# A change to a kernel

A Trainium2 kernel in Tile. Each change is traced through the code before it is run; then its result is given, and at the end why.

## The inputs

From the reference program:

~~~python
kernel_name = 'mk_adj_resnorm_d4_adj_256_c5a1b3'
~~~

The reference program's inputs, by name, type and shape:

~~~text
x: float32 [3327, 256]
adj: float32 [3327, 3327]
L0_gnn_W: float32 [256, 512]
L1_gnn_gcn_w: float32 [256, 256]
L1_gnn_gcn_b: float32 [256]
L1_gnn_ln_g: float32 [256]
L1_gnn_ln_b: float32 [256]
L1_gnn_w_in: float32 [256, 1024]
L1_gnn_conv_w: float32 [512, 4]
L1_gnn_conv_b: float32 [512]
L1_gnn_w_xp: float32 [512, 48]
L1_gnn_w_dt: float32 [16, 512]
L1_gnn_b_dt: float32 [512]
L1_gnn_A_log: float32 [512, 16]
L1_gnn_D_skip: float32 [512]
L1_gnn_w_out: float32 [512, 256]
L2_gnn_W: float32 [256, 256]
L2_gnn_attn_src: float32 [1, 256]
L2_gnn_attn_dst: float32 [1, 256]
L3_gnn_W1: float32 [64, 256]
L3_gnn_W2: float32 [64, 64]
L3_gnn_W3: float32 [64, 256]
L3_gnn_U1: float32 [2, 256, 256]
L3_gnn_U2: float32 [2, 256, 256]
L3_gnn_ln_g: float32 [256]
L3_gnn_ln_b: float32 [256]
~~~

## The kernel

This version passes the check below. Parts that the changes do not touch are left out, as marked.

~~~python
import math
from contextlib import ExitStack, nullcontext
import concourse.bass as bass
import concourse.tile as tile
from concourse import mybir
from concourse.masks import make_identity
from concourse._compat import with_exitstack
F32 = mybir.dt.float32
BF16 = mybir.dt.bfloat16
I32 = mybir.dt.int32
AF = mybir.ActivationFunctionType
ALU = mybir.AluOpType
AX = mybir.AxisListType
PSUM = bass.MemoryType.PSUM
DRAM = bass.MemoryType.DRAM
P = 128
D = 256
EPS = 1e-5
JH = 13
J0 = 4
JC = 9
JM = 3
TILE = 122
AHEAD = 96
SPLIT = 54
WC = 512
DI = 512
NG = DI // P
DS = 16
DTR = 16
DA = 64
BIG = 40.0
TOP_P = 0.9
NEG = -1e30
SEG = 128
RP0, RPT = 6, 6
UNDER = 24.0
HUGE = 1e38
J3 = 5
# ... lines 40 to 45 stand in the diff
    nc = tc.nc
    nt = -(-n // P)
    npad = nt * P
    nh = nt // 2
    consts = ctx.enter_context(tc.tile_pool(name="consts", bufs=1))
    keep = ctx.enter_context(tc.tile_pool(name="keep", bufs=1))
    small = ctx.enter_context(tc.tile_pool(name="small", bufs=4))
    ident = consts.tile([P, P], F32, name="ident")
    make_identity(nc, ident)
    eps_t = consts.tile([P, 1], F32, name="eps_t")
    nc.vector.memset(eps_t, EPS)
    rdeg = consts.tile([P, nt], F32, name="rdeg")
    X = keep.tile([P, nt, D], F32, name="X")
    F = keep.tile([P, nt, D + 1], F32, name="F")
# ... lines 60 to 71 left out
        nc.scalar.activation(std, var, AF.Sqrt, bias=eps_t)
# ... lines 73 to 85 left out
    def transposed(pool, psum, src, name):
        pt = psum.tile([P, D // P, P], F32, name="ps")
# ... lines 88 to 93 left out
        pa = psum.tile([P, 2, WC], F32, name="acc")
        own, mix = pa[:, 0, :], pa[:, 1, :]
        p1, p2, p5 = (own[:, k * (HD + 1):(k + 1) * (HD + 1)] for k in range(3))
        p3, p4, p6, p7 = (mix[:, k * HD:(k + 1) * HD] for k in range(4))
        for j0 in range(0, nh, JS):
            m = min(JS, nh - j0)
            at = atp.tile([P, 2, 2, JS, P], F32, name="at")
            for r in range(2):
                nc.sync.dma_start(at[:, r, :, :m, :], a["adjT"][2 * i + r].rearrange("p (h j) r -> p h j r", h=2)[:, :, j0:j0 + m, :])
            cb = cmb.tile([P, 3, JS, P], F32, name="cb")
# ... lines 104 to 119 left out
        acc = psum.tile([P, D], F32, name="acc")
        for j0 in range(0, nt, 4):
            m = min(4, nt - j0)
            pt = psum.tile([P, 4, P], F32, name="ps")
            for j in range(m):
                nc.tensor.transpose(pt[:, j, :], w[:, (j0 + j) * P:(j0 + j + 1) * P], ident)
            wt = pool.tile([P, 4, P], F32, name="wt", bufs=3)
# ... lines 127 to 131 left out
    wkq = [keep.tile([P, 2, 2 * DA], F32, name=f"wkq{h}") for h in range(2)]
# ... lines 133 to 138 left out
            pt = psum.tile([DA, P], F32, name="ps")
# ... lines 140 to 142 left out
            pw = psum.tile([P, DA], F32, name="ps")
# ... lines 144 to 146 left out
    with tc.tile_pool(name="l1b", bufs=1) as wpool, tc.tile_pool(name="l1at", bufs=2) as l1at:
        X0 = F[:, :, :D]
        with tc.tile_pool(name="l0", bufs=1) as pool, tc.tile_pool(name="l0w", bufs=2) as work, \
                tc.tile_pool(name="l0at", bufs=3) as atp, tc.tile_pool(name="l0c", bufs=2) as cmb, \
                tc.tile_pool(name="l0p", bufs=2, space=PSUM) as psum:
            xa = pool.tile([P, nt, D + 1], F32, name="xa")
# ... lines 153 to 163 left out
                    xt = work.tile([P, D // P, J0 * P], F32, name="xt")
# ... lines 165 to 206 left out
        with tc.tile_pool(name="l1aw", bufs=1) as cwork, tc.tile_pool(name="l1c", bufs=2) as ch, \
                tc.tile_pool(name="l1t", bufs=4) as tmp, tc.tile_pool(name="l1s", bufs=2) as work, \
                tc.tile_pool(name="l1y", bufs=1, space=PSUM) as ypsum, \
                tc.tile_pool(name="l1p", bufs=1, space=PSUM) as psum, \
                tc.tile_pool(name="l1a", bufs=2, space=PSUM) as apsum, \
                tc.tile_pool(name="l1d", bufs=1, space=DRAM) as l1d, \
                tc.tile_pool(name="l1q", bufs=1, space=PSUM) as cpsum:
# ... lines 214 to 221 left out
            rest, part = scratch()[:rows3, 0, :D], wpool.tile([rows3, D], BF16, name="part")
# ... lines 223 to 276 left out
                def __init__(self, engine):
                    self.engine = engine
                def __getattr__(self, name):
                    op = getattr(self.engine, name)
                    if not pinned:
                        return op
                    return lambda *x, **k: tc.keep_in_program_order(op(*x, **k))
# ... lines 284 to 300 left out
                    return psum.tile([P, WC], F32, name="ps")
                banks[c].append(banks[c].pop(0))
                x = banks[c][-1]
                return psum.tile([P, WC], F32, name="ps") if x == "ps" else ypsum.tile([P, DI], F32, name=x)
# ... lines 305 to 319 left out
                        cb = cpsum.tile([P, DI], F32, name="cb")
# ... lines 321 to 324 left out
                            at = l1at.tile([P, JC, P], F32, name="at")
# ... lines 326 to 353 left out
                    def turn(it=it, h=h):
                        c = next(x for x in range(nch) if it * P < ends[x])
                        i = it * P - starts[c]
                        if i == 0:
                            hTs[c] = ch.tile([P, D // P, WC], F32, name="hT", bufs=3)
                        pt = psum.tile([P, WC], F32, name="ps")
                        for k in range(2):
                            ten.transpose(pt[:, k * P:(k + 1) * P], h[:, k * P:(k + 1) * P], ident)
                        for k in range(2):
                            act.activation(hTs[c][:, k, i:i + P], pt[:, k * P:(k + 1) * P], AF.Identity,
                                                 scale=g1[:, k:k + 1], bias=b1[:, k:k + 1])
# ... lines 365 to 427 left out
                po = cpsum.tile([P, WC], F32, name="cb")
# ... lines 429 to 444 left out
                def __init__(self, c):
                    self.c, self.w = c, ends[c] - starts[c]
# ... lines 447 to 498 left out
                def finish(self):
                    c, w, e1 = self.c, self.w, self.e1
                    vec.tensor_sub(e1, e1, self.e)
                    vec.scalar_tensor_tensor(e1, self.v, 0.0, e1, op0=ALU.max, op1=ALU.add)
                    du = ch.tile([P, NG, WC], F32, name="du", bufs=1)[:, :, :w]
                    vec.tensor_mul(du, e1, us[c])
                    xs[c] = e1, du
# ... lines 506 to 513 left out
                ps = psum.tile([P, DI], F32, name="ps")
# ... lines 515 to 568 left out
                po = psum.tile([P, WC], F32, name="ps")[:, :D]
# ... lines 570 to 609 left out
            for k, (c, s) in enumerate(states):
# ... lines 611 to 703 left out
                part = min(q, max(0, SPLIT - 4 * m - duty(c, s) // 2)) if len(uses) > 1 else q
# ... lines 705 to 717 left out
            for i in range(m):
# ... lines 719 to 722 left out
                measured(mv, X[:, it, :])
# ... lines 724 to 726 left out
                act.activation(X[:, it, :], X[:, it, :], AF.Identity, scale=rs, bias=nb)
                ready = it + 1
                while valued < ready:
                    values(True)
            values(True)
    half = nt // 2 * P
    nseg = npad // SEG
    with tc.tile_pool(name="l3", bufs=1) as pool, tc.tile_pool(name="l3d", bufs=1, space=DRAM) as dram:
        kT = [pool.tile([2 * DA, half], F32, name=f"kT{p}") for p in range(2)]
        qd = [dram.tile([nt, 2 * DA, P], F32, name=f"qd{p}") for p in range(2)]
        mhalf = pool.tile([P, 1], F32, name="mhalf")
        nc.vector.memset(mhalf, -0.5)
# ... lines 739 to 748 stand in the diff
            nc.scalar.copy(q[query, :], ps[query, :])
            for x in (0, DA):
                nc.sync.dma_start(qd[p][it, x:x + DA, :], q[query, :])
        xf0 = F[:, nt - 1, :D]
        q0 = F[:, nt - 2, :P]
        def spread_first(acc, at_tile):
            for j0 in range(0, nt, JH):
                m = min(JH, nt - j0)
                at = at_tile()
                nc.sync.dma_start(at[:, :m, :], a["adjT"][0][:, j0:j0 + m, :])
                for j in range(m):
                    x = nc.tensor.matmul(acc, at[:, j, :], X[:, j0 + j, :],
                                         start=(j0 + j == 0), stop=(j0 + j == nt - 1))
                    if j0 + j == nt - 8:
                        yield x
            nc.gpsimd.tensor_scalar(xf0, X[:, 0, :], rdeg[:, 0:1], None, op0=ALU.mult)
            nc.vector.scalar_tensor_tensor(xf0, acc, rdeg[:, 0:1], xf0, op0=ALU.mult, op1=ALU.add)
            nc.sync.dma_start(q0, qd[0][0])
        def layer2_any():
            with tc.tile_pool(name="l2", bufs=1) as pool, tc.tile_pool(name="l2w", bufs=2) as work, \
                    tc.tile_pool(name="l2p", bufs=3, space=PSUM) as psum:
# ... lines 770 to 775 left out
                for it in range(nt):
                    xt = transposed(work, psum, X[:, it, :], "xt")
                    po = psum.tile([P, D], F32, name="acc")
# ... lines 779 to 781 left out
                    for k, v in enumerate((asr, ads)):
                        scr = work.tile([P, D], F32, name="scr")
                        nc.vector.scalar_tensor_tensor(scr, H[:, it, :], 1.0, v, op0=ALU.mult, op1=ALU.mult,
                                                       accum_out=col[:, it, k:k + 1])
                for j0 in range(0, nt, 4):
                    m = min(4, nt - j0)
                    pt = psum.tile([P, 4, P], F32, name="ps")
# ... lines 789 to 801 left out
                    neg = small.tile([P, 1], F32, name="neg")
# ... lines 803 to 823 left out
                    key_and_query(work, psum.tile([P, P], F32, name="ps"), 0, it, xt)
                halves = iter(ats)
                for _ in spread_first(psum.tile([P, D], F32, name="acc"), lambda: next(halves)):
                    pass
        with tc.tile_pool(name="l2c", bufs=1) as cpool:
# ... lines 829 to 832 left out
            with tc.tile_pool(name="l2a", bufs=1) as wpool, \
# ... lines 834 to 840 left out
                    pt = psum.tile([P, 4, P], F32, name="ps")
# ... lines 842 to 858 left out
                pm = psum.tile([2, P], F32, name="ps")
# ... lines 860 to 864 left out
                ps = psum.tile([1, 1], F32, name="ps")
# ... lines 866 to 874 left out
            def layer2():
                with tc.tile_pool(name="l2", bufs=1) as pool, tc.tile_pool(name="l2w", bufs=2) as work, \
                        tc.tile_pool(name="l2at", bufs=4) as atp, \
                        tc.tile_pool(name="l2p", bufs=3, space=PSUM) as psum:
                    def project(it):
                        xt = transposed(work, psum, X[:, it, :], "xt")
                        key_and_query(work, psum.tile([P, P], F32, name="ps"), 0, it, xt)
                    for it in range(nt):
                        acc = psum.tile([P, D + 1], F32, name="acc")
                        for j0 in range(0, nt, JH):
                            m = min(JH, nt - j0)
                            if it:
                                at = atp.tile([P, JH, P], F32, name="at")
                                nc.sync.dma_start(at[:, :m, :], a["adjT"][it][:, j0:j0 + m, :])
                            else:
                                at = ats[j0 // JH]
# ... lines 891 to 906 left out
                        nc.vector.tensor_add(o, o, X[:, it, :])
# ... lines 908 to 911 left out
                        nc.gpsimd.tensor_scalar(X[:, it, :], o, mv[:, 0:1], rs, op0=ALU.subtract, op1=ALU.mult)
                    spread = spread_first(psum.tile([P, D + 1], F32, name="acc")[:, :D],
                                          lambda: atp.tile([P, JH, P], F32, name="at"))
                    with tc.issue_after(next(spread).ins):
                        project(nt - 1)
                    for _ in spread:
                        pass
            with tc.If(nc.values_load(fit[0:1, 0:1]) > 0) as small_scores:
# ... lines 920 to 926 stand in the diff
        for k, x in enumerate((-0.5, -1.0, 0.3, 1.5)):
            nc.vector.memset(factors[:, k:k + 1], x)
        ones = pool.tile([P, 8 * max(RP0, RPT)], F32, name="ones")
        nc.vector.memset(ones, 1.0)
        count = pool.tile([P, 8], F32, name="count")
# ... lines 932 to 934 left out
        if npad > n:
            nc.vector.reduce_sum(valid, ident[:, P - (npad - n):], axis=AX.X)
# ... lines 937 to 939 left out
        Y = F[:, :, :D]
        G = pool.tile([P, nt, D], F32, name="G")
        tots, vs, kepts = ([pool.tile([P, nt], F32, name=f"{x}{p}") for p in range(2)] for x in ("tot", "v", "kept"))
        here = tc.keep_in_program_order
        def in_order(op):
            return lambda *x, **k: tc.keep_in_program_order(op(*x, **k))
        def scores(work, psum, p, q, e):
            copy = in_order(nc.scalar.copy) if p else nc.scalar.copy
            if npad > n:
                nc.gpsimd.memset(e[:, n:], NEG)
            halves = e.rearrange("p (h c) -> p h c", h=2)
# ... lines 951 to 962 stand in the diff
                    copy(halves[:, :, c0:c0 + ws[0]], pl[:, :, :ws[0]])
                else:
# ... lines 965 to 970 stand in the diff
                m = min(J3, nt - j0)
                at = atp.tile([P, J3, P], F32, name="at")
                nc.sync.dma_start(at[:, :m, :], a["adjT"][it][:, j0:j0 + m, :])
                for j in range(m):
                    nc.tensor.matmul(acc, at[:, j, :], rhs[:, j0 + j, :],
                                     start=(j0 + j == 0), stop=(j0 + j == nt - 1))
                    if (j0 + j) % each == each - 1 or j0 + j == nt - 1:
                        yield None
            yield acc
        def diffused(work, atp, psum, p, it, out, each=J3):
            rd = rdeg[:, it:it + 1]
            t = work.tile([P, D], F32, name="t")
            nc.gpsimd.tensor_scalar(t, (Y if p else X)[:, it, :], rd, None, op0=ALU.mult)
            if p:
                s = work.tile([P, D], F32, name="s")
                nc.sync.dma_start(s, sd[it])
                nc.gpsimd.tensor_tensor(t, t, s, op=ALU.add)
            for acc in aggregated(atp, psum, it, Y if p else X, each):
                if acc is None:
                    yield
            d = work.tile([P, D], F32, name="xf", bufs=DL + 3)
            nc.vector.scalar_tensor_tensor(d, acc, rd, t, op0=ALU.mult, op1=ALU.add)
            out.append(d)
        def attended(work, psum, e, rhs, tp=2, copy=nc.scalar.copy):
            acc = psum.tile([P, D], F32, name="acc")
            for j0 in range(0, nt, 4):
                m = min(4, nt - j0)
                pt = psum.tile([P, 4, P], F32, name="tp", bufs=tp)
                for j in range(m):
                    nc.tensor.transpose(pt[:, j, :], e[:, (j0 + j) * P:(j0 + j + 1) * P], ident)
                wt = work.tile([P, 4, P], F32, name="wt", bufs=3)
                copy(wt[:, :m, :], pt[:, :m, :])
                for j in range(m):
                    nc.tensor.matmul(acc, wt[:, j, :], rhs[:, j0 + j, :],
                                     start=(j0 + j == 0), stop=(j0 + j == nt - 1))
                yield None
            yield acc
        def last_of(steps):
            *_, x = steps
# ... lines 1010 to 1016 stand in the diff
            top = work.tile([P, 8 * rounds], F32, name="top")
# ... lines 1018 to 1052 stand in the diff
            def t(name):
                return t1(sm, name)
# ... lines 1055 to 1061 stand in the diff
            here(nc.scalar.activation(e, e, AF.Exp, bias=neg[:, 1:2], accum_out=total))
            yield
            lim = t("lim")
            nc.gpsimd.tensor_scalar(lim, total, -TOP_P, None, op0=ALU.mult)
            c1 = t("c1")
            nc.vector.reciprocal(c1, root)
            nc.vector.tensor_mul(c1, c1, total)
# ... lines 1069 to 1071 left out
            yield
            here(nc.scalar.activation(junk, e, AF.Relu, bias=nc1, accum_out=f1))
            yield
            here(nc.scalar.activation(junk, e, AF.Sign, bias=c1, scale=-1.0, accum_out=sg))
            yield
            nc.vector.tensor_scalar(k1, sg, -0.5, npad / 2, op0=ALU.mult, op1=ALU.add)
# ... lines 1078 to 1095 left out
            s, dm, ends, same = t("s"), t("dm"), t1(sm, "ends", 2), t("same")
# ... lines 1097 to 1101 left out
            here(nc.scalar.activation(junk, e, AF.Relu, bias=nc2, accum_out=f2))
            yield
            here(nc.scalar.activation(junk, e, AF.Sign, bias=c2, scale=-1.0, accum_out=sg))
            yield
            nc.vector.tensor_scalar(k2, sg, -0.5, npad / 2, op0=ALU.mult, op1=ALU.add)
            nc.vector.scalar_tensor_tensor(m2, k2, c2, f2, op0=ALU.mult, op1=ALU.add)
            nc.vector.reciprocal(s, s)
            nc.vector.tensor_sub(dm, m1, m2)
            nc.vector.tensor_mul(s, s, dm)
            nc.vector.tensor_scalar(s, s, ends[:, 0:1], ends[:, 1:2], op0=ALU.max, op1=ALU.min)
            nc.vector.reciprocal(s, s)
            c3 = t("c3")
            nc.vector.scalar_tensor_tensor(c3, c2, UNDER, m2, op0=ALU.mult, op1=ALU.add)
            nc.vector.tensor_scalar(c3, c3, lim, s, op0=ALU.add, op1=ALU.mult)
            nc.vector.scalar_tensor_tensor(c3, c3, c2, big, op0=ALU.add, op1=ALU.max)
            rest, base = t("rest"), t("base")
# ... lines 1118 to 1124 stand in the diff
                yield
                segment_tops(cand[:, h * half // SEG * 8:], z, half // SEG)
                yield
            nc.gpsimd.tensor_scalar(base, base, rest, total, op0=ALU.add, op1=ALU.subtract)
            nc.gpsimd.tensor_scalar(rest, big, 1.0, base, op0=ALU.is_lt, op1=ALU.mult)
            base = rest
            top = ranked(work, cand, RPT)
            cs = crossing(work, v, top, base, lim, ALU.subtract, ALU.is_le)
            yield
            r = t1(sm, "r", 2)
            nc.vector.tensor_add(cs, cs, top)
            nc.vector.tensor_scalar(top, top, v, None, op0=ALU.is_equal)
            nc.vector.scalar_tensor_tensor(cs, cs, lim, top, op0=ALU.is_le, op1=ALU.mult, accum_out=r[:, 1:])
            upper = cand[:, half // SEG * 8:]
            nc.vector.tensor_scalar(upper, upper, v, 0.0, op0=ALU.is_equal, op1=ALU.add, accum_out=r[:, :1])
            nc.vector.tensor_sub(r[:, :1], r[:, 1:], r[:, :1])
            drops = sm.tile([P, 2, 8], F32, name="drop")
            nc.vector.tensor_tensor(drops, count[:, None, :].to_broadcast([P, 2, 8]),
                                    r[:, :, None].to_broadcast([P, 2, 8]), op=ALU.is_ge)
            nc.vector.tensor_scalar(drops, drops, -HUGE, v, op0=ALU.mult, op1=ALU.add)
            sums = t1(sm, "sums", 2)
            for i, c in enumerate((0, half)):
                drop = drops[:, i, :]
                part = e[:, c:c + half]
                with tc.issue_after(bound[0].ins):
                    nc.vector.match_replace(part[:, ::-1], drop, part[:, ::-1], 0.0)
                if halves:
                    nc.vector.scalar_tensor_tensor(part, part, v, part, op0=ALU.is_ge, op1=ALU.mult,
                                                   accum_out=sums[:, i:i + 1])
            yield
            if halves:
                nc.vector.tensor_add(kept, sums[:, :1], sums[:, 1:])
            else:
                nc.vector.scalar_tensor_tensor(e, e, v, e, op0=ALU.is_ge, op1=ALU.mult, accum_out=kept)
# ... lines 1159 to 1194 stand in the diff
            h = work.tile([P, D], F32, name="h")
            nc.vector.scalar_tensor_tensor(h, acc, f, xf, op0=ALU.mult, op1=ALU.add)
            xb = work.tile([P, D], F32, name="t")
            nc.gpsimd.tensor_tensor(xb, X[:, it, :], b3, op=ALU.add)
            mv = small.tile([P, 2], F32, name="mv")
            stats(mv, h)
            rs = small.tile([P, 1], F32, name="rs")
            power(rs, mv)
            yield
            nc.gpsimd.tensor_scalar(h, h, mv[:, 0:1], rs, op0=ALU.subtract, op1=ALU.mult)
            nc.gpsimd.tensor_tensor(h, h, g3, op=ALU.mult)
            nc.gpsimd.tensor_tensor(h, h, xb, op=ALU.add)
            yield
            mv = small.tile([P, 2], F32, name="mv")
            stats(mv, h, here)
            rs = small.tile([P, 1], F32, name="rs")
            power(rs, mv)
            yield
            nb = small.tile([P, 1], F32, name="nb")
            nc.gpsimd.tensor_scalar(nb, mv[:, 0:1], rs, -1.0, op0=ALU.mult, op1=ALU.mult)
            here(nc.scalar.activation(h, h, AF.Identity, scale=rs, bias=nb))
            m = min(P, n - it * P)
            nc.sync.dma_start(out[it * P:it * P + m, :], h[:m, :])
            yield
        def unresolved(sm, psum, p):
            tol = 4e-6
            tot, v, kept = tots[p], vs[p], kepts[p]
            a, f1, f2 = (sm.tile([P, nt], F32, name=x, bufs=1) for x in ("fa", "f1", "f2"))
            nc.vector.scalar_tensor_tensor(a, tot, -TOP_P, kept, op0=ALU.mult, op1=ALU.add)
            nc.vector.scalar_tensor_tensor(f1, tot, tol, a, op0=ALU.mult, op1=ALU.add)
            nc.vector.tensor_scalar(f1, f1, 0.0, None, op0=ALU.is_ge)
            nc.vector.tensor_sub(a, a, v)
            nc.vector.scalar_tensor_tensor(f2, tot, -tol, a, op0=ALU.mult, op1=ALU.add)
# ... lines 1228 to 1234 stand in the diff
            nc.vector.reduce_sum(fl[:, nt:], pf, axis=AX.X)
            return fl
        def both(*parts):
# ... lines 1238 to 1245 stand in the diff
                    nc.sync.dma_start(q, qd[p][t])
                else:
                    q = q0
                es[t] = work.tile([P, npad], F32, name="e", bufs=4)
# ... lines 1250 to 1282 stand in the diff
                    def search(t):
                        if 0 <= t < nt:
# ... lines 1285 to 1295 stand in the diff
                        for _ in range(products * len(more)):
                            next(spread, None)
                        if pair:
                            next(logits, None)
                        next(values, None)
# ... lines 1301 to 1303 left out
                    next(result, None)
# ... lines 1305 to 1307 left out
                    next(logits, None)
                    next(result, None)
                    for _ in range(3 * len(more)):
# ... lines 1311 to 1313 left out
                    next(values, None)
                    search(i)
                    next(result, None)
                    slot(3, i + 1, True)
                    slot(3, i + 1, True)
                    for _ in result:
                        pass
                    both(logits)
                    search(i)
                    slot(5, i + 2)
                    search(i + 1)
                    search(i)
                    slot(5, i + 1)
                    slot(4, i + 1)
                    both(spread)
# ... lines 1329 to 1335 stand in the diff
            fi1 = pool.tile([1, nt + 1], I32, name="fi1")
            nc.vector.tensor_copy(fi0, fl0)
            nc.vector.tensor_scalar_add(fl, fl, fl0[:, nt:])
            nc.vector.tensor_copy(fi1, fl)
        def top_p(work, sm, pw, e, total):
            lim = limit(sm, total)
            junk = work.tile([P, n], BF16, name="junk", bufs=1)
            c, d, mass = (t1(sm, x) for x in ("c", "d", "mass"))
            nc.vector.memset(c, 2.0 ** -7)
            def over():
                nc.vector.scalar_tensor_tensor(junk, e, c, e, op0=ALU.is_ge, op1=ALU.mult, accum_out=mass)
            for step in (8, 4, 2, 1):
                over()
                hi, lo = (2.0 ** (step // 2), 2.0 ** -(step // 2)) if step > 1 else (1.0, 0.5)
                nc.vector.tensor_scalar(d, mass, lim, hi - lo, op0=ALU.is_ge, op1=ALU.mult)
# ... lines 1351 to 1368 left out
            kept = t1(sm, "kept")
            nc.vector.scalar_tensor_tensor(e, e, 1.0, r, op0=ALU.mult, op1=ALU.mult, accum_out=kept)
            return kept
        def again(p, it):
            with tc.tile_pool(name="l3w", bufs=2) as work, tc.tile_pool(name="l3s", bufs=1) as sm, \
                    tc.tile_pool(name="l3at", bufs=2) as atp, tc.tile_pool(name="l3p", bufs=2, space=PSUM) as psum:
# ... lines 1375 to 1403 left out
    nt = -(-n // P)
    npad = nt * P
# ... lines 1406 to 1451 left out
~~~

## The check

Each version is built for the chip and then run in the instruction-level simulator with its race detector on. The run must end, and the outputs must be finite and agree with the reference within bounds. A version can fail by a data race, a semaphore race, a deadlock, NaN or inf, wrong values, a read of memory that it has not written, or a refusal by the build. The simulator fills memory that was never written with NaN and refuses most reads of bytes that still belong to an earlier tile. Tile gives a tile its slot at its first write; tiles of one tag take their slots in the order in which the code first writes them, while other ready work may be reordered; a deadlock over slots is found when the kernel is built.

## Change 1, to the kernel above

~~~diff
--- before.py
+++ after.py
@@ -40,6 +40,7 @@
 DL = 1
 HD = D // 2
 JS = 5
+JQ = 2
 KC = 416
 @with_exitstack
 def gnn_kernel(ctx: ExitStack, tc: tile.TileContext, n: int, a: dict, out: bass.AP):
@@ -739,10 +740,20 @@
         def power(rs, mv):
             nc.gpsimd.tensor_scalar(rs, mv[:, 1:2], EPS, None, op0=ALU.add)
             nc.gpsimd.tensor_tensor(rs, rs, mhalf, op=ALU.pow)
+        fixed = False
+        class Fixed:
+            def __init__(self, engine):
+                self.engine = engine
+            def __getattr__(self, name):
+                op = getattr(self.engine, name)
+                if not fixed:
+                    return op
+                return lambda *x, **k: tc.keep_in_program_order(op(*x, **k))
+        tensor, vector = Fixed(nc.tensor), Fixed(nc.vector)
         def key_and_query(work, ps, p, it, xt):
             h, j = divmod(it * P, half)
             for k in range(2):
-                nc.tensor.matmul(ps, wkq[h][:, k, :], xt[:, k, :], start=(k == 0), stop=(k == 1))
+                tensor.matmul(ps, wkq[h][:, k, :], xt[:, k, :], start=(k == 0), stop=(k == 1))
             key, query = (slice(x * DA, (x + 1) * DA) for x in (h, 1 - h))
             nc.scalar.copy(kT[p][key, j:j + P], ps[key, :])
             q = work.tile([2 * DA, P], F32, name="q")
@@ -920,7 +931,7 @@
                 layer2()
             with small_scores.Else():
                 layer2_any()
-        sd = dram.tile([nt, P, D], F32, name="sd")
+        sd, gd = (dram.tile([nt, P, D], F32, name=x) for x in ("sd", "gd"))
         u1, u2 = (load(pool, x) for x in ("U1", "U2"))
         g3, b3 = (load_row(pool, x) for x in ("ln3_g", "ln3_b"))
         factors = pool.tile([P, 4], F32, name="factors")
@@ -951,12 +962,11 @@
             for c0 in range(0, half, KC):
                 pl = psum.tile([P, 2, 512], F32, name="sc", bufs=1)
                 ws = [min(KC, n - c0 - h * half) for h in range(2)]
-                with tc.high_priority() if not p else nullcontext():
-                    for h, w in enumerate(ws):
-                        k = slice(h * DA, (h + 1) * DA)
-                        mm = nc.tensor.matmul(pl[:, h, :w], q[k, :], kT[p][k, c0:c0 + w], start=True, stop=True)
-                        if p:
-                            here(mm)
+                for h, w in enumerate(ws):
+                    k = slice(h * DA, (h + 1) * DA)
+                    mm = tensor.matmul(pl[:, h, :w], q[k, :], kT[p][k, c0:c0 + w], start=True, stop=True)
+                    if p:
+                        here(mm)
                 if p:
                     yield
                 if ws[0] == ws[1]:
@@ -965,6 +975,105 @@
                     for h, w in enumerate(ws):
                         copy(halves[:, h, c0:c0 + w], pl[:, h, :w])
                 yield
+        def products(pa, y, w, b):
+            own, mix = pa[:, 0, :], pa[:, 1, :]
+            a11, a12, s1, a22, s2, s3, s4 = w
+            b11, b21, b22, t1, t2, t3, t4 = b
+            for k, (acc, x, v) in enumerate(((own[:, :HD], a11, b11), (own[:, HD:D], a12, b21), (own[:, D:D + HD], s1, t1),
+                                             (mix[:, :HD], s4, b22), (mix[:, HD:D], a22, t4),
+                                             (mix[:, D:D + HD], s2, t2), (mix[:, D + HD:], s3, t3))):
+                tensor.matmul(acc, x, v[:, y, :], start=(y == 0 and k in (0, 3)), stop=(y == nh - 1 and k in (2, 6)))
+        def combined(a11, a12, a21, a22, s2, s3, s4):
+            vector.tensor_sub(s3, a11, a21)
+            vector.tensor_add(a21, a21, a22)
+            vector.tensor_sub(s2, a21, a11)
+            vector.tensor_sub(s4, a12, s2)
+            return a11, a12, a21, a22, s2, s3, s4
+        def assembled(work, pa):
+            own, mix = pa[:, 0, :], pa[:, 1, :]
+            c = work.tile([P, 2, D], F32, name="c")
+            u = work.tile([P, 2, HD], F32, name="u", bufs=1)
+            u0, u1 = u[:, 0, :], u[:, 1, :]
+            vector.tensor_copy(u0, own[:, :HD])
+            vector.tensor_add(c[:, 0, :HD], own[:, HD:D], u0)
+            vector.tensor_add(u0, mix[:, D:D + HD], u0)
+            vector.tensor_add(u1, mix[:, D + HD:], u0)
+            vector.tensor_add(u0, own[:, D:D + HD], u0)
+            vector.tensor_add(c[:, 0, HD:], mix[:, :HD], u0)
+            vector.tensor_sub(c[:, 1, :HD], u1, mix[:, HD:D])
+            vector.tensor_add(c[:, 1, HD:], own[:, D:D + HD], u1)
+            return c
+        def blocks(x, t):
+            b11, b12, b21, b22 = (x[:, h * nh:(h + 1) * nh, k * HD:(k + 1) * HD] for h in range(2) for k in range(2))
+            t1, t2, t3, t4 = t
+            vector.tensor_sub(t1, b12, b11)
+            vector.tensor_sub(t2, b22, t1)
+            vector.tensor_sub(t3, b22, b12)
+            vector.tensor_sub(t4, t2, b21)
+            return b11, b21, b22, t1, t2, t3, t4
+        def own_part(it):
+            nc.gpsimd.tensor_scalar(F[:, it, :D], X[:, it, :], rdeg[:, it:it + 1], None, op0=ALU.mult)
+        def with_own(c, it, out):
+            vector.scalar_tensor_tensor(F[:, it, :D], c, rdeg[:, it:it + 1], F[:, it, :D], op0=ALU.mult, op1=ALU.add)
+            out.append(F[:, it, :D])
+        def diffused_first(quads, psum, it, out):
+            own_part(it)
+            acc = psum.tile([P, 2, 512], F32, name="acc")[:, 0, :D]
+            for j0 in range(0, nt, 4 * JQ):
+                m = min(4 * JQ, nt - j0)
+                at = quads.tile([P, 4 * JQ, P], F32, name="at", bufs=3)
+                nc.sync.dma_start(at[:, :m, :], a["adjT"][it][:, j0:j0 + m, :])
+                for j in range(m):
+                    tensor.matmul(acc, at[:, j, :], X[:, j0 + j, :], start=(j0 + j == 0), stop=(j0 + j == nt - 1))
+                yield
+            with_own(acc, it, out)
+        def diffused_pair(quads, psum, i, b, out):
+            def part(j0):
+                m = min(JQ, nh - j0)
+                at = quads.tile([P, 4 * JQ, P], F32, name="at", bufs=3).rearrange("p (r h j) k -> p r h j k", r=2, h=2)
+                for r in range(2):
+                    nc.sync.dma_start(at[:, r, :, :m, :], a["adjT"][2 * i + r].rearrange("p (h j) r -> p h j r", h=2)[:, :, j0:j0 + m, :])
+                cb = quads.tile([P, 3, JQ, P], F32, name="cb", bufs=2)
+                return combined(*(at[:, r, h, :m, :] for r in range(2) for h in range(2)), *(cb[:, k, :m, :] for k in range(3)))
+            for r in range(2):
+                own_part(2 * i + r)
+            pa = psum.tile([P, 2, 512], F32, name="acc")
+            ahead = part(0)
+            for j0 in range(0, nh, JQ):
+                w, ahead = ahead, part(j0 + JQ) if j0 + JQ < nh else None
+                for j in range(min(JQ, nh - j0)):
+                    products(pa, j0 + j, [x[:, j, :] for x in w], b)
+                    yield
+            c = assembled(quads, pa)
+            for r in range(2):
+                with_own(c[:, r, :], 2 * i + r, out)
+        def attended_pair(quads, psum, es, b):
+            pa = psum.tile([P, 2, 512], F32, name="acc")
+            wts, ws = [], []
+            def turn(j):
+                pt = psum.tile([P, 4, P], F32, name="tp")
+                for r, e in enumerate(es):
+                    for h in range(2):
+                        tensor.transpose(pt[:, 2 * r + h, :], e[:, (h * nh + j) * P:(h * nh + j + 1) * P], ident)
+                wts.append(quads.tile([P, 4, P], F32, name="wt", bufs=4))
+                nc.scalar.copy(wts[-1], pt)
+            def mix():
+                wt = wts.pop(0)
+                sw = quads.tile([P, 3, P], F32, name="sw", bufs=3)
+                ws.append(combined(*(wt[:, k, :] for k in range(4)), *(sw[:, k, :] for k in range(3))))
+            for j in range(3):
+                turn(j)
+            for j in range(2):
+                mix()
+            yield None
+            for j in range(nh):
+                if j + 3 < nh:
+                    turn(j + 3)
+                if wts:
+                    mix()
+                products(pa, j, ws.pop(0), b)
+                yield None
+            yield assembled(quads, pa)
         def aggregated(atp, psum, it, rhs, each=J3):
             acc = psum.tile([P, D], F32, name="acc")
             for j0 in range(0, nt, J3):
@@ -1010,7 +1119,7 @@
             return x
         def segment_tops(cand, z, m=nseg):
             for s in range(m):
-                nc.vector.max(cand[:, s * 8:(s + 1) * 8], z[:, s * SEG:(s + 1) * SEG])
+                vector.max(cand[:, s * 8:(s + 1) * 8], z[:, s * SEG:(s + 1) * SEG])
         def candidates(work):
             return work.tile([P, nseg * 8], F32, name="cand")
         def ranked(work, cand, rounds):
@@ -1018,35 +1127,52 @@
             rest = work.tile([P, nseg * 8], F32, name="rest", bufs=1)
             for r in range(rounds):
                 left = rest if r else cand
-                nc.vector.max(top[:, r * 8:(r + 1) * 8], left)
+                vector.max(top[:, r * 8:(r + 1) * 8], left)
                 if r + 1 < rounds:
-                    nc.vector.match_replace(rest, top[:, r * 8:(r + 1) * 8], left, NEG)
+                    vector.match_replace(rest, top[:, r * 8:(r + 1) * 8], left, NEG)
             return top
         def crossing(work, v, top, base, lim, add=ALU.add, reached=ALU.is_ge):
             k = top.shape[1]
             cs = work.tile([P, k], F32, name="cs", bufs=1)
-            nc.vector.tensor_tensor_scan(cs, ones[:, :k], top, initial=base, op0=ALU.mult, op1=add)
+            vector.tensor_tensor_scan(cs, ones[:, :k], top, initial=base, op0=ALU.mult, op1=add)
             over = work.tile([P, k], F32, name="over", bufs=1)
-            nc.vector.scalar_tensor_tensor(over, cs, lim, top, op0=reached, op1=ALU.mult)
-            nc.vector.reduce_max(v, over, axis=AX.X)
+            vector.scalar_tensor_tensor(over, cs, lim, top, op0=reached, op1=ALU.mult)
+            vector.reduce_max(v, over, axis=AX.X)
             return cs
         def t1(sm, name, w=1):
             return sm.tile([P, w], F32, name=name)
         def limit(sm, total):
             lim = t1(sm, "lim")
-            nc.vector.tensor_scalar_mul(lim, total, TOP_P)
+            vector.tensor_scalar_mul(lim, total, TOP_P)
             return lim
         def search_short(work, sm, e, total, v, kept):
             cand = candidates(work)
-            segment_tops(cand, e)
-            top = ranked(work, cand, RP0)
+            for k in range(nseg):
+                vector.max(cand[:, k * 8:(k + 1) * 8], e[:, k * SEG:(k + 1) * SEG])
+                if k % 5 == 4 and k + 1 < nseg - 1:
+                    yield
+            yield
+            top = work.tile([P, 8 * RP0], F32, name="top")
+            rest = work.tile([P, nseg * 8], F32, name="rest", bufs=1)
             neg = t1(sm, "neg")
-            nc.vector.tensor_scalar_mul(neg, top[:, 0:1], -1.0)
-            nc.scalar.activation(e, e, AF.Exp, bias=neg, accum_out=total)
+            for r in range(RP0):
+                left = rest if r else cand
+                vector.max(top[:, r * 8:(r + 1) * 8], left)
+                if r == 0:
+                    vector.tensor_scalar_mul(neg, top[:, 0:1], -1.0)
+                    nc.scalar.activation(e, e, AF.Exp, bias=neg, accum_out=total)
+                if r + 1 < RP0:
+                    vector.match_replace(rest, top[:, r * 8:(r + 1) * 8], left, NEG)
+                yield
             nc.scalar.activation(top, top, AF.Exp, bias=neg)
             crossing(work, v, top, 0.0, limit(sm, total))
-            nc.vector.scalar_tensor_tensor(e, e, v, e, op0=ALU.is_ge, op1=ALU.mult, accum_out=kept)
-            yield
+            yield
+            sums = t1(sm, "sums", 2)
+            for h in range(2):
+                part = e[:, h * half:(h + 1) * half]
+                vector.scalar_tensor_tensor(part, part, v, part, op0=ALU.is_ge, op1=ALU.mult, accum_out=sums[:, h:h + 1])
+                yield
+            vector.tensor_add(kept, sums[:, :1], sums[:, 1:])
         junks = [None]
         bound = [None]
         def search_long(work, sm, e, total, v, kept, halves=False):
@@ -1055,7 +1181,7 @@
             m8, neg, root = t1(sm, "m8", 8), t1(sm, "neg", 2), t("root")
             nc.vector.max(m8, e[:, :KC])
             nc.gpsimd.tensor_scalar(neg, factors[:, :2], m8[:, 0:1], None, op0=ALU.mult)
-            junk = junks[0] = junks[0] or work.tile([P, npad], BF16, name="junk", bufs=1)
+            junk = junks[0] = junks[0] or lone.tile([P, npad], BF16, name="junk", bufs=1)
             yield
             here(nc.scalar.activation(junk, e, AF.Exp, bias=neg[:, 0:1], scale=0.5, accum_out=root))
             yield
@@ -1118,7 +1244,7 @@
             cand = candidates(work)
             for h, r in enumerate((rest, base)):
                 part = e[:, h * half:(h + 1) * half]
-                z = work.tile([P, half], F32, name="z", bufs=1)
+                z = lone.tile([P, half], F32, name="z", bufs=1)
                 x = nc.vector.scalar_tensor_tensor(z, part, c3, part, op0=ALU.is_lt, op1=ALU.mult, accum_out=r)
                 if h:
                     here(x)
@@ -1159,36 +1285,39 @@
             yield
         def normalizer(sm, kept, total):
             f = t1(sm, "f")
-            nc.vector.scalar_tensor_tensor(f, total, 1e-12, kept, op0=ALU.mult, op1=ALU.max)
-            nc.vector.reciprocal(f, f)
+            vector.scalar_tensor_tensor(f, total, 1e-12, kept, op0=ALU.mult, op1=ALU.max)
+            vector.reciprocal(f, f)
             return f
-        def first(work, psum, it, acc, f, xf):
-            xa = work.tile([P, D], F32, name="h")
+        def first(work, psum, it, acc, f, xf, tag="pj"):
+            xa = acc if tag == "tp" else work.tile([P, D], F32, name="h")
             nc.scalar.mul(xa, acc, f)
             yield
-            pt = psum.tile([P, 4, P], F32, name="pj")
+            pt = psum.tile([P, 4, P], F32, name=tag)
             for i, v in enumerate((xf, xa)):
                 for k in range(2):
-                    nc.tensor.transpose(pt[:, 2 * i + k, :], v[:, k * P:(k + 1) * P], ident)
+                    tensor.transpose(pt[:, 2 * i + k, :], v[:, k * P:(k + 1) * P], ident)
             xt = work.tile([P, 4, P], F32, name="xt", bufs=1)
-            nc.vector.tensor_copy(xt, pt)
-            yield
-            ps = psum.tile([P, 2, D], F32, name="pj")
-            pg = psum.tile([P, 2, D], F32, name="pj")
+            vector.tensor_copy(xt, pt)
+            yield
+            ps = psum.tile([P, 4, P], F32, name=tag).rearrange("p (k x) d -> p k (x d)", k=2)
             for k in range(4):
-                mm = nc.tensor.matmul(ps[:, 0, :], xt[:, k, :], (u1 if k < 2 else u2)[:, 0, k % 2, :],
-                                      start=(k == 0), stop=(k == 3))
-                if k == 0:
-                    tc.keep_in_program_order(mm)
+                tensor.matmul(ps[:, 0, :], xt[:, k, :], (u1 if k < 2 else u2)[:, 0, k % 2, :], start=(k == 0), stop=(k == 3))
             for k in range(2):
-                nc.tensor.matmul(ps[:, 1, :], xt[:, k, :], u1[:, 1, k, :], start=(k == 0), stop=(k == 1))
-            for k in range(2):
-                nc.tensor.matmul(pg[:, 0, :], xt[:, 2 + k, :], u2[:, 1, k, :], start=(k == 0), stop=(k == 1))
+                tensor.matmul(ps[:, 1, :], xt[:, k, :], u1[:, 1, k, :], start=(k == 0), stop=(k == 1))
             s = work.tile([P, D], F32, name="s")
-            nc.vector.tensor_add(s, ps[:, 0, :], X[:, it, :])
+            vector.tensor_add(s, ps[:, 0, :], X[:, it, :])
             nc.sync.dma_start(sd[it], s)
             nc.scalar.copy(Y[:, it, :], ps[:, 1, :])
-            nc.scalar.copy(G[:, it, :], pg[:, 0, :])
+            yield
+            pg = psum.tile([P, 4, P], F32, name=tag).rearrange("p (k x) d -> p k (x d)", k=2)
+            for k in range(2):
+                tensor.matmul(pg[:, 0, :], xt[:, 2 + k, :], u2[:, 1, k, :], start=(k == 0), stop=(k == 1))
+            if tag == "pj":
+                nc.scalar.copy(G[:, it, :], pg[:, 0, :])
+            else:
+                g = work.tile([P, D], F32, name="g")
+                nc.scalar.copy(g, pg[:, 0, :])
+                nc.sync.dma_start(gd[it], g)
             key_and_query(work, pg[:, 1, :P], 1, it, xt[:, 2:, :])
             yield
         def second(work, psum, it, acc, f, xf):
@@ -1228,7 +1357,7 @@
             nc.vector.scalar_tensor_tensor(f1, f2, 0.0, f1, op0=ALU.is_lt, op1=ALU.mult)
             nc.vector.tensor_scalar(f1, f1, -1.0, 1.0, op0=ALU.mult, op1=ALU.add)
             nc.vector.tensor_mul(f1[:, nt - 1:], f1[:, nt - 1:], valid)
-            pf = psum.tile([1, nt], F32, name="acc")
+            pf = psum.tile([P, 4, P], F32, name="tp")[:1, 0, :nt]
             nc.tensor.matmul(pf, ones[:, 0:1], f1, start=True, stop=True)
             fl = pool.tile([1, nt + 1], F32, name=f"fl{p}")
             nc.vector.tensor_copy(fl[:, :nt], pf)
@@ -1238,8 +1367,7 @@
             parts = list(parts)
             while parts:
                 parts = [x for x in parts if next(x, parts) is not parts]
-        with tc.tile_pool(name="l3w", bufs=2) as work, tc.tile_pool(name="l3s", bufs=4) as sm, \
-                tc.tile_pool(name="l3at", bufs=3) as atp:
+        with tc.tile_pool(name="l3w", bufs=2) as work, tc.tile_pool(name="l3s", bufs=4) as sm:
             def start(p, t, es, searches, search):
                 if p or t:
                     q = work.tile([2 * DA, P], F32, name="q")
@@ -1250,33 +1378,75 @@
                 searches[t] = search(work, sm, es[t], *(x[p][:, t:t + 1] for x in (tots, vs, kepts)),
                                      **({"halves": True} if p and t == nt - 1 else {}))
                 return scores(work, psum, p, q, es[t])
-            with tc.tile_pool(name="l3p", bufs=2, space=PSUM) as psum:
-                es, searches, xfs, todo = {}, {}, [xf0], None
-                for i in range(-1, nt):
-                    parts = []
-                    if i + 1 < nt:
-                        parts.append(start(0, i + 1, es, searches, search_short))
-                    more = range(len(xfs), min(nt, i + DL + 2))
-                    for j in more[:1]:
-                        parts.append(diffused(work, atp, psum, 0, j, xfs))
-                    both(*parts)
-                    if todo is not None:
-                        next(todo)
-                    if i + 1 < nt:
-                        next(searches[i + 1])
-                    for j in more[1:]:
-                        both(diffused(work, atp, psum, 0, j, xfs))
-                    if i >= 0:
-                        f = normalizer(sm, kepts[0][:, i:i + 1], tots[0][:, i:i + 1])
-                        values = attended(work, psum, es[i], X)
+            with tc.tile_pool(name="l3p", bufs=2, space=PSUM) as psum, tc.tile_pool(name="l3a", bufs=1) as quads:
+                fixed = True
+                es, searches, xfs, todo, queue = {}, {}, [xf0], [], []
+                flat = G.rearrange("p t d -> p (t d)")
+                b = blocks(X, [flat[:, k * nh * HD:(k + 1) * nh * HD].rearrange("p (t d) -> p t d", t=nh) for k in range(4)])
+                def look():
+                    while queue and next(queue[0], queue) is queue:
+                        queue.pop(0)
+                def finish():
+                    while queue:
+                        look()
+                def logits(t):
+                    return start(0, t, es, searches, search_short) if t < nt else iter(())
+                def stage(spread, steps, groups, ends):
+                    for k in range(steps):
+                        next(spread, None)
+                        if k % 2:
+                            next(ends, None)
+                        else:
+                            next(groups, None)
+                        look()
+                    for _ in groups:
+                        pass
+                    for _ in ends:
+                        pass
+                for _ in logits(0):
+                    pass
+                queue.append(searches[0])
+                x = diffused_first(quads, psum, 1, xfs)
+                for _ in x:
+                    look()
+                for _ in logits(1):
+                    look()
+                finish()
+                queue.append(searches[1])
+                for i in range(nh):
+                    spread = diffused_pair(quads, psum, i + 1, b, xfs) if i + 1 < nh else iter(())
+                    ends = todo or [iter(()), iter(())]
+                    stage(spread, 7, logits(2 * i + 2), ends[0])
+                    finish()
+                    if i + 1 < nh:
+                        queue.append(searches[2 * i + 2])
+                    values = attended_pair(quads, psum, (es[2 * i], es[2 * i + 1]), b)
+                    for _ in range(8):
                         next(values)
-                        if todo is not None:
-                            next(todo)
-                        todo = first(work, psum, i, last_of(values), f, xfs[i])
-                        next(todo)
-                both(todo)
+                        look()
+                    stage(spread, 6, logits(2 * i + 3), ends[1])
+                    for _ in spread:
+                        pass
+                    finish()
+                    if i + 1 < nh:
+                        queue.append(searches[2 * i + 3])
+                    for _ in range(6):
+                        next(values)
+                        look()
+                    c = next(values)
+                    todo = []
+                    for r in range(2):
+                        it = 2 * i + r
+                        f = normalizer(sm, kepts[0][:, it:it + 1], tots[0][:, it:it + 1])
+                        todo.append(first(quads, psum, it, c[:, r, :], f, xfs[it], "tp"))
+                        next(todo[r])
+                both(*todo)
                 fl0 = unresolved(sm, psum, 0)
-            with tc.tile_pool(name="l3q", bufs=3, space=PSUM) as psum:
+                fixed = False
+            for x in (slice(0, JH), slice(JH, nt)):
+                nc.sync.dma_start(G[:, x, :], gd[x].rearrange("t p d -> p t d"))
+            with tc.tile_pool(name="l3q", bufs=3, space=PSUM) as psum, tc.tile_pool(name="l3at", bufs=3) as atp, \
+                    tc.tile_pool(name="l3b", bufs=2) as lone:
                 es, searches, xfs = {}, {}, []
                 result = iter(())
                 for i in range(-2, nt + 1):
@@ -1285,11 +1455,11 @@
                             next(searches[t])
                     values, logits, spread = iter(()), iter(()), iter(())
                     if 0 < i:
-                        values = attended(work, psum, es[i - 1], G, 3, in_order(nc.scalar.copy))
+                        values = attended(lone, psum, es[i - 1], G, 3, in_order(nc.scalar.copy))
                     if i + 2 < nt:
                         logits = start(1, i + 2, es, searches, search_long)
                     more = range(len(xfs), min(nt, i + DL + 1))
-                    spread = (x for j in more for x in diffused(work, atp, psum, 1, j, xfs, 1))
+                    spread = (x for j in more for x in diffused(lone, atp, psum, 1, j, xfs, 1))
                     def slot(products, looks, pair=False):
                         if pair:
                             next(logits, None)
@@ -1329,7 +1499,7 @@
                     search(i)
                     if 0 < i:
                         f = normalizer(sm, kepts[1][:, i - 1:i], tots[1][:, i - 1:i])
-                        result = second(work, psum, i - 1, next(values), f, xfs[i - 1])
+                        result = second(lone, psum, i - 1, next(values), f, xfs[i - 1])
                 both(result)
                 fl = unresolved(sm, psum, 1)
             fi0 = pool.tile([1, nt + 1], I32, name="fi0")
~~~

### Trace

1. Inventory of the diff, in order.
   - JQ = 2 is added.
   - A `Fixed` wrapper gives `tensor` and `vector`. While `fixed` is true, each of their ops goes through `tc.keep_in_program_order`. `key_and_query` uses `tensor`.
   - A DRAM tile `gd` joins `sd`.
   - `scores` drops its high priority.
   - New functions: `products`, `combined`, `assembled` (tags c, u), `blocks`, `own_part`, `with_own`, `diffused_first`, `diffused_pair` (tags at, cb, acc) and `attended_pair` (tags acc, tp, wt, sw).
   - `search_short` becomes a stepped generator with halved sums. `junk` and `z` move to a pool `lone`.
   - `first` gains `tag`, works in place on `acc`, and is split by one more `yield`. Its PSUM tiles are pt, ps and pg under one tag.
   - `unresolved` takes its PSUM from tag tp.
   - The pass-0 driver is rewritten over row pairs, with pool `l3a` (bufs=1) as `quads`. G is reloaded from `gd`, and pass 1 gets pools `l3at` and `l3b`.

2. Sizes. `G[:, x, :]` is loaded over 0..JH and JH..nt, and `half` is covered in steps of KC = 416. Two 13-row halves give nt = 26, nh = 13, half = 1664 = 4 × 416, npad = 3328. These fit the code: nh is the length of each of the four block lists.

3. PSUM of `l3p`, bufs=2. Tag sc is [P,2,512] with bufs=1, two banks. Tag acc is [P,2,512] × 2, four banks. Tag tp is [P,4,P] × 2, two banks. That is 8 of 8. `unresolved` now uses tp, so no ninth bank appears. It fits.

4. Is `products` sound on `has_written`? Bank own gets k = 0,1,2 and bank mix gets k = 3..6. `start` is set at y = 0 only for k = 0 and k = 3, the first matmul of each bank. The Trainium skill's PSUM page allows this idiom: `first_mm` only on the first matmul in the bank, with disjoint columns, so the later groups find clear bits and overwrite. Columns run 0..384 and 0..512 without overlap. Closed by `k in (0, 3)`.

5. Operands of `assembled`: each vector op has one PSUM input and one SBUF input, for example `own[:, HD:D]` with `u0`. The PSUM page's limit of one PSUM tensor input per VectorE instruction holds. The read of u1 follows its write on line `add(u1, mix[:, D + HD:], u0)`.

6. Generator counts. `diffused_pair` yields 13 times; the driver takes 7 + 6 = 13, then `for _ in spread` runs the assembly and `with_own`. `attended_pair` yields 1 + 13 times; the driver takes 8 + 6 = 14, and the next `next` returns c. `scores` yields four times; stage drains any rest with `for _ in groups`. The counts agree.

7. Are es[2i], es[2i+1] masked before they are read? At i = 0, `finish()` precedes `queue.append(searches[1])`, and the finish after stage 1 completes searches[1]. At i = 6, searches[13] was queued at the end of i = 5 and is finished after stage 1 of i = 6. Four e slots hold 2i..2i+3; es[2i+4] is written one trip later, after the transposes of es[2i]. Closed.

8. Aliases in F. xf0 is F row 25, overwritten by `own_part(25)` at i = 11; row 0's `first` read it in stage 1 of i = 1. `Y[:, it, :]` overwrites F row it after `xf` was transposed. The scratch in G is 4 × 13 × 128 = 6656 = 26 × 256 floats, and with tag "tp" G is not written until the reload from `gd`. Closed.

9. Tag c, bufs=1, is shared by the spread and the attended assemblies. The attended c of trip i is read by the transposes of ends[0] in stage 1 and ends[1] in stage 2 of trip i+1. Both are drained before `for _ in spread: pass` writes the next c. Each waiting write follows its releasing reads. Closed.

10. Tags wt (4) and sw (3) in `attended_pair`: at j = 0, wt 0..3 and sw 0..2 are live. At j = 1, wt 4 and sw 3 need products 0, already issued. At j = 12 no new turn is made. at (3) and cb (2): `ahead` holds one step in advance, so two are live. Closed.

11. Tag xt, bufs=1, in `quads`. In the loop, ends[0] is drained in stage 1 before ends[1] is resumed in stage 2, so xt of row 2i is dead before xt of row 2i+1 is written. No overlap there.

12. What happens after the loop, in `both(*todo)`? Here todo holds two generators, rows 24 and 25, each resumed once (only `nc.scalar.mul` done). `both` alternates them one step each:
   - Round 1: row 24 writes pt24, then `vector.tensor_copy(xt, pt)` into xt24. Row 25 writes pt25, then its copy into xt25.
   - Round 2: row 24's ps matmuls read xt24; row 25's ps matmuls read xt25.
   - Round 3: row 24's pg matmuls and `key_and_query` read `xt[:, 2 + k, :]` and `xt[:, 2:, :]` of xt24; then row 25 the same.

13. Slots in that order. xt has one slot, so the copy into xt25 must wait for the release of xt24, which needs all its accessors, the pg24 and key matmuls of round 3 included. Could these go early? `tp` tiles are first written in code order: pt24, pt25, ps24, ps25, pg24, pg25. So pg24 takes its slot only after ps25 is first written. The ps25 matmul reads xt25. The chain is xt25 copy → pg24 matmul → ps25 matmul → xt25 copy, a cycle.

14. Is there a way out? `fixed = True` still holds at this point (`fixed = False` follows `unresolved`), so the tensor order ps25 before pg24 is also kept explicitly. That is a second edge closing the same cycle. `xt` carries `bufs=1` explicitly and both calls pass `quads`, so no second slot exists. The two tp slots do not help either: pt25 keeps one until the xt25 copy. The old driver passed one `todo` to `both`, so no such overlap occurred.

15. Remaining places. SBUF of pass 0: e 53,248 bytes, X, F and G near 80,000, quads about 39,000, kT 13,312; with the left-out constants the sum cannot be formed exactly. The pass-1 moves to `lone` bind the name before any call of `search_long`. `gd` rows are all written for 0..25 before the reload.

16. Weighing. The slot cycle in `both(*todo)` lies in straight-line traced code and holds on every schedule, so slot assignment at build time meets it. A space refusal is possible but not shown. The forecast is a deadlock over the xt slot, with row 24's late matmuls behind row 25's.

Verdict before the run: it deadlocks (chance of passing: 5 in 100).

### Result

The version deadlocked.

~~~text
DeadlockException: Deadlock detected!
Tile q_22938 (needed by I-22939, InstDMACopy from kernel.py::1374) is waiting for a slot of tag 'q' (without tag= or offset=, a tile's tag is its name) of pool 'l3w' (bufs=2); all of that tag's slots are held by q_22786, q_22814.
Tile e_23419 (needed by I-23436, InstMemset from kernel.py::960) is waiting for a slot of tag 'e' (without tag= or offset=, a tile's tag is its name) of pool 'l3w' (bufs=4); all of that tag's slots are held by e_22788, e_22816, e_22940, e_23141.
Tile xt_22707 (needed by I-22708, InstTensorCopy from kernel.py::751) is waiting for a slot of tag 'xt' (without tag= or offset=, a tile's tag is its name) of pool 'l3a' (bufs=1); all of that tag's slots are held by xt_22700.
If the tiles on a line above must be live at the same time, raise bufs= for their tag or give some of them another tag.
  line 1618, in kernel: with tile.TileContext(nc) as tc:
~~~

## Trying a fix

Steps 12 to 14 found this fault: the last line's xt_22707, wanted by I-22708, is row 25's xt, and xt_22700, holder of the only `xt` slot of `l3a`, is row 24's. The `q` and `e` lines name later `l3w` tiles, likely pass 1's, queued behind. One row must finish first.

~~~diff
--- before.py
+++ after.py
@@ -1441,5 +1441,6 @@
                         todo.append(first(quads, psum, it, c[:, r, :], f, xfs[it], "tp"))
                         next(todo[r])
-                both(*todo)
+                for x in todo:
+                    both(x)
                 fl0 = unresolved(sm, psum, 0)
                 fixed = False
~~~

Row 24 now issues its `pg` matmuls and its key product before row 25 writes its `xt`, so the one slot is released by work that precedes the wait; `stage` already drains the two rows in that manner. No tile or byte is added. The remaining risk is a fault that the deadlock hid. The tag counts in steps 9 and 10 hold. Chance of passing: 77 in 100.

The patched version passed the check.

The run confirms that draining row 24 wholly before row 25 lets the version build and pass. It does not show how much of the old alternation could have been kept, and the patched version was not run on a chip. The patch cures the fault for the check. It gives up the step-by-step overlap of the last two rows. The printed code shows no second place: `stage` drains each of `ends` before the other is resumed.

## Why change 1 failed

A tile frees its slot only after its last use. No use of it may be ordered behind the first write of the tile that waits for that slot, nor behind anything that depends on that write. The fault comes from `bufs=1`, the order kept while `fixed` is true, and the check's text on tiles of one tag. Before the change, `both(todo)` drained one row alone, so no second row's `xt` stood between.

On a chip. The build stops while the instructions are being ordered, so no program exists and nothing reaches a chip.

The trace in hindsight. Steps 11 to 14 decided it: step 11 found the single `xt` slot safe inside the loop, step 12 laid out the rounds after it, and steps 13 and 14 closed the cycle.

One wording is too wide: step 5 says that each vector op of `assembled` has one PSUM and one SBUF input, but `vector.tensor_copy(u0, own[:, :HD])` has the PSUM input alone. Its conclusion, at most one PSUM input, stands.

With the nt = 26 that step 2 infers, since `n` is not printed, the recounts hold: 8 PSUM banks, 13 and 14 generator steps, 6656 floats of scratch, 53,248 bytes of `e`, and about 39,000 in `quads` (38,912).

Step 15 left the SBUF sum open because of left-out constants. The patched version has the same tiles and builds, so the check found the space sufficient. The conclusions of steps 4 to 10, on values and slots elsewhere, are supported by its pass in the simulator.

To carry over. When generators that share a tag are interleaved, write out the order of first writes and last uses of its tiles per round, including the drain after the loop. Check that no use of a tile is ordered behind the first write of the tile that waits for its slot; with `bufs=1` that is the very next tile of the tag.
